# A change to a kernel

A Trainium2 kernel in raw Bass. Each change is traced through the code before it is run; then its result is given, and at the end why.

## The inputs

From the reference program:

~~~python
kernel_name = 'mk_flamingo_gated_d2_seqx_r8_71bb53'
~~~

The reference program's inputs, by name, type and shape:

~~~text
x: float32 [16, 64, 512]
ctx_1024: float32 [16, 64, 128]
_lenS2: int32 [16]
mask_SxS2_ff0: float32 [64, 64]
g_xattn: float32 [2]
g_ffn: float32 [2]
L0_xattn_L_sy: float32 [64, 64]
L0_xattn_L_gy_w: float32 [64, 128]
L0_xattn_L_gy_b: float32 [64]
L0_xattn_L_yy_w: float32 [512, 64]
L0_xattn_L_yy_b: float32 [512]
L0_xattn_L_ys: float32 [256, 512]
L0_xattn_L_ss: float32 [256, 64]
L0_xattn_L_gs_w: float32 [256, 128]
L0_xattn_L_gs_b: float32 [256]
L0_xattn_Wa_s: float32 [64, 64]
L0_xattn_Wa_h: float32 [64, 128]
L0_xattn_ba: float32 [64]
L0_xattn_conv_w: float32 [10, 1, 101]
L0_xattn_Wa_f: float32 [64, 10]
L0_xattn_va: float32 [64]
L0_ffn_gate_w: float32 [16, 512]
L0_ffn_bias: float32 [16]
L0_ffn_Wg: float32 [16, 256, 512]
L0_ffn_Wu: float32 [16, 256, 512]
L0_ffn_Wd: float32 [16, 512, 256]
L0_ffn_Sg: float32 [256, 512]
L0_ffn_Su: float32 [256, 512]
L0_ffn_Sd: float32 [512, 256]
L1_ffn_gate_w: float32 [16, 512]
L1_ffn_w_gate_up: float32 [16, 256, 512]
L1_ffn_w_down: float32 [16, 512, 128]
L1_ffn_shared_w_gate_up: float32 [1024, 512]
L1_ffn_shared_w_down: float32 [512, 512]
~~~

## The kernel

This version passes the check below. Parts that the changes do not touch are left out, as marked.

~~~python
from contextlib import ExitStack
import numpy as np
import concourse.bass as bass
from concourse import mybir
ALU = mybir.AluOpType
# ... lines 6 to 11 stand in the diff
P = 128
B, L, H = 16, 64, 512
T, D, HS = 64, 128, 64
A, FCH, KW = 64, 10, 101
NTOK = B * L
NT = NTOK // P
HC = H // P
PAD = 13
KWP = KW + 2 * PAD
NU = T // 2
# ... lines 22 to 38 stand in the diff
NEG = -1e30
def constants():
    p = np.arange(P)
    cols = {
        "ident": np.eye(P),
        "dmask": (p[:, None] // B == np.arange(8)[None, :]),
        "bsel": (p[:, None] % B == np.arange(B)[None, :]),
        "bdmask": (p[:, None] // T == np.arange(B)[None, :] // 8),
        "tcount": np.broadcast_to(np.arange(T)[None, :], (P, T)),
        "half": np.full((P, 2 * NT), -0.5),
# ... lines 49 to 63 left out
def build(nc, a, out, stage):
    _, where = constants()
    with ExitStack() as ctx:
        def sb(name, shape, dt=F32):
            return ctx.enter_context(nc.sbuf_tensor(name, shape, dt))
# ... lines 69 to 72 left out
        bank = [ps(f"bank{i}") for i in range(8)]
        const = sb("const", [P, sum(n for _, n in where.values())])
        def cn(name, rows=P):
            at, n = where[name]
            return const[0:rows, at:at + n]
        ident = cn("ident")
        xres = sb("xres", [P, NT, H])
        hid = sb("hid", [P, NT, H])
        hidT = sb("hidT", [P, HC, NTOK])
# ... lines 82 to 90 left out
        maskb = sb("maskb", [B, T])
        lys = sb("lys", [P, HC, 4 * HS])
        lss = sb("lss", [HS, 4 * HS])
        lgs = sb("lgs", [D, 4 * HS])
        gsb = sb("gsb", [HS, 4])
        wasT = sb("wasT", [HS, 2, A])
        wahT = sb("wahT", [D, A])
        bacol = sb("bacol", [P, 1])
        convp = sb("convp", [FCH, KWP])
        wafT = sb("wafT", [FCH, A])
        va2 = sb("va2", [P, 2])
        lgyT = sb("lgyT", [D, HS])
        lsyT = sb("lsyT", [HS, HS])
# ... lines 104 to 126 stand in the diff
        pact = sb("pact", [P, NU * B])
        th = sb("th", [P, NU * B])
# ... lines 129 to 138 stand in the diff
        lb = sb("lb", [HS, B])
        tc = sb("tc", [HS, B])
# ... lines 141 to 148 stand in the diff
        ga = [sb(f"ga{i}", [P, 256]) for i in range(2)]
# ... lines 150 to 157 stand in the diff
        sc2 = sb("sc2", [P, NT, E])
        smax = sb("smax", [P, NT])
        top8 = sb("top8", [P, NT, 8])
        idx8 = sb("idx8", [P, NT, 8], U32)
        idxf = sb("idxf", [P, NT * KM])
        onehot = sb("onehot", [P, NT * KM, E])
        ohs = sb("ohs", [P, NT * KM, E])
# ... lines 165 to 191 left out
        hd = [nc.dram_tensor(f"hid_d{m}", [NTOK, H], F32).ap() for m in range(2)]
        yd = [nc.dram_tensor(f"y_d{m}", [mo.NB * P, H], F32).ap() for m, mo in enumerate(MOES)]
        amask = sb("amask", [P, T])
        ctxD = sb("ctxD", [P, B, D])
        qb = [sb(f"qb{i}", [P, R * L]) for i in range(2)]
        kb = [sb(f"kb{i}", [P, G, T]) for i in range(2)]
        vb = [sb(f"vb{i}", [P, P]) for i in range(2)]
        sm = [sb(f"sm{i}", [P, G, T]) for i in range(2)]
        amax = [sb(f"amax{i}", [P, G]) for i in range(2)]
# ... lines 201 to 217 stand in the diff
                  (lys[:, :, :], a["lysT"]), (lss[:, :], a["lssT"]), (lgs[:, :], a["lgsT"]), (gsb[:, :], a["gsb"]),
                  (wasT[:, 0, :], a["wasT"]), (wasT[:, 1, :], a["wasT"]), (wahT[:, :], a["wahT"]), (bacol[0:A, :], a["ba"]),
                  (bacol[A:P, :], a["ba"]), (wafT[:, :], a["wafT"]),
                  (lgyT[:, :], a["lgyT"]), (lsyT[:, :], a["lsyT"]), (gyb[:, :], a["gyb"]), (yyT[:, :], a["yyT"]),
                  (gates_g[:, :], a["gg"]), (gw[:, :, :, :], a["gw"]), (bias0[:, :], a["bias0"]),
                  (amask[0:T, :], a["amask"]), (amask[T:P, :], a["amask"]),
                  (ctxD[0:T, :, :], a["ctxD"]), (ctxD[T:P, :, :], a["ctxD"])]
        NW = len(WLOADS) + 3
        @block.sync
        def _(sp):
            for i in range(NT):
                sp.dma_start(xres[:, i, :], a["x"][i * P:(i + 1) * P, :]).then_inc(s["x_in"], 16)
            for dst, src in WLOADS:
                sp.dma_start(dst, src).then_inc(s["w_in"], 16)
            sp.wait_ge(s["init_rdy"], 1)
            sp.dma_start(convp[:, PAD:PAD + KW], a["convw"]).then_inc(s["w_in"], 16)
            sp.dma_start(va2[0:A, 1:2], a["va"]).then_inc(s["w_in"], 16)
            sp.dma_start(va2[A:P, 0:1], a["va"]).then_inc(s["w_in"], 16)
            sp.wait_ge(s["comb_rdy"], 1)
            sp.dma_start(comb_d[0:KWP, :], comb[0:KWP, :]).then_inc(s["comb_st"], 16)
            sp.wait_ge(s["comb_st"], 16)
            windows = bass.AP(comb_d.tensor, 0, [[A, T], [1, T * A]])
            for half in range(2):
                sp.dma_start(tr_f[half * T:(half + 1) * T, :], windows).then_inc(s["toep_in"], 16)
            def mixture(m):
                mo = MOES[m]
# ... lines 244 to 252 stand in the diff
                    sp.wait_ge(s["hid_rdy"], (2 * m + 1) * NT + i + 1)
                    sp.dma_start(hd[m][i * P:(i + 1) * P, :], hid[:, i, :]).then_inc(q("hid_st"), 16)
                sp.wait_ge(q("eb_rdy"), 1)
                sp.wait_ge(q("sh_o"), NT * mo.shared)
# ... lines 257 to 278 stand in the diff
                sp.wait_ge(s["f1_yg_used"], MOES[1].K * (i + 1))
                sp.dma_start(out[i * P:(i + 1) * P, :], xres[:, i, :]).then_inc(s["out_done"], 16)
            sp.wait_ge(s["out_done"], 16 * NT)
        @block.vector
        def _(v):
            ch = [0]
            def link(ins):
                ch[0] += 1
                ins.then_inc(s["dchain"], 1)
                v.wait_ge(s["dchain"], ch[0])
            v.memset(convp[:, :], 0.0)
# ... lines 290 to 297 stand in the diff
            v.memset(alr[:, :], 0.0).then_inc(s["alT_rdy"], 1)
            v.memset(alr2[:, :], 0.0).then_inc(s["s_rdy"], 1)
            def layernorm_stats():
                for i in range(NT):
                    ins = v.bn_stats(stats[:, i, :], xres[:, i, :])
                link(ins)
# ... lines 304 to 306 left out
                v.tensor_scalar(vareps[:, :], mv[:, :, 1], EPS, None, ALU.add).then_inc(s["stat_rdy"], 1)
            def layernorm_apply(n):
                v.wait_ge(s["rstd_rdy"], n)
                if n >= 3:
                    v.wait_ge(s["f0_hid_st"], 16 * NT)
                for i in range(NT):
                    src, dst = xres[:, i, :], hid[:, i, :]
                    if n == 3:
                        src = src.rearrange("p (g r d) -> p g r d", g=G, r=R)
                        dst = dst.rearrange("p (r g d) -> p g r d", g=G, r=R)
                    v.tensor_scalar(dst, src, mv[:, i, 0:1], rstd[:, i:i + 1], ALU.subtract,
                                    ALU.mult).then_inc(s["hid_rdy"], 1)
            def transposed(n):
                for i in range(NT):
                    v.wait_ge(s["tr_rdy"], (n - 1) * NT + i + 1)
                    src = bank[i % 2][:, :].rearrange("p (c t) -> p c t", c=HC)
                    if n == 3:
                        dst = hidT[:, :, :].rearrange("p c t -> p (c t)").rearrange(
# ... lines 325 to 327 left out
                        ins.then_inc(s["tr_used"], 1)
                    else:
                        v.tensor_copy(hidT[:, :, i * P:(i + 1) * P], src).then_inc(s["tr_used"], 1)
            v.wait_ge(s["x_in"], 16 * NT)
# ... lines 332 to 334 left out
            v.wait_ge(s["w_in"], 16 * NW)
# ... lines 336 to 339 left out
            for g in (0, 1, 3):
                v.tensor_scalar(lss[:, g * HS:(g + 1) * HS], lss[:, g * HS:(g + 1) * HS], 0.5, None, ALU.mult)
            link(v.memset(nmax[:, :], 0.0))
            v.tensor_scalar(maskb[:, :], cn("tcount", B), lens_f[:, 0:1], NEG, ALU.is_ge, ALU.mult).then_inc(s["w_ready"], 1)
            for n in range(8):
                g, hf = n // 2, n % 2
                v.wait_ge(s["pre_mm"], n + 1)
                v.tensor_scalar(pre[:, hf * 32:(hf + 1) * 32, g, :],
                                bank[n % 2][0:HS, :].rearrange("p (l b) -> p l b", b=B), gsb[:, g:g + 1],
                                2.0 if g == 2 else 1.0, ALU.add, ALU.mult).then_inc(s["pre_used"], 1)
# ... lines 350 to 357 stand in the diff
            v.tensor_tensor(ctx3[:, 2, :], ctxr[:, :], ctx3[:, 1, :], ALU.subtract).then_inc(s["ctx_rest"], 1)
            v.wait_ge(s["toep_hi"], 1)
            v.tensor_tensor(tr_f[T:P, :], tr_f[T:P, :], toepA[T:P, :], ALU.subtract).then_inc(s["toep_rest"], 1)
# ... lines 361 to 381 stand in the diff
                                cn("dmask").unsqueeze(1).unsqueeze(3).broadcast_to([P, 4, 8, 2]),
                                ALU.mult).then_inc(s["x_rdy"], 1)
                v.wait_ge(s["eb_rdy"], l + 1)
# ... lines 385 to 403 stand in the diff
                clink(v.scalar_tensor_tensor(lb[:, :], tg[:, 1, :], 1.0, c2[:, :], ALU.add, ALU.mult))
                v.scalar_tensor_tensor(c2[:, :], lb[:, :], 0.5, la[:, :], ALU.mult, ALU.add).then_inc(s["c2_rdy"], 1)
                v.wait_ge(s["tc_rdy"], l + 1)
                v.wait_ge(s["shist_rdy"], l + 1)
                v.scalar_tensor_tensor(s2[:, :], tg[:, 3, :], 1.0, tc[:, :], ALU.add, ALU.mult).then_inc(s["s_rdy"], 1)
                assert k[0] == PER
            ch[0] += L * PER
            for i in range(NT):
                v.wait_ge(s["y_mm"], i + 1)
                ins = v.scalar_tensor_tensor(xres[:, i, :], bank[i % 2][:, :], gates_g[:, 0:1], xres[:, i, :], ALU.mult,
                                             ALU.add)
                ins.then_inc(s["x1_rdy"], 1)
            v.wait_ge(s["x1_rdy"], NT)
            link(v.tensor_scalar(halfg[:, :], gates_g[:, :], 0.5, None, ALU.mult))
            def route(m):
                mo = MOES[m]
                K, NB, NK = mo.K, mo.NB, NT * mo.K
                q = lambda n: s[f"{mo.tag}_{n}"]
                g_ffn = gates_g[:, 2 + m:3 + m]
                if m == 0:
                    v.wait_ge(q("act_done"), 1)
# ... lines 425 to 427 left out
                else:
                    v.wait_ge(q("logit_mm"), 1)
# ... lines 430 to 472 left out
                v.tensor_scalar(ebi[:, 0:NB], ebf[:, 0:NB], float(E - 1), None, ALU.min).then_inc(q("eb_rdy"), 1)
# ... lines 474 to 498 left out
            def shared(m):
# ... lines 500 to 507 left out
                    v.tensor_tensor(zb[p_][:, :], ga[p_][:, :], hb[:, 256:512], ALU.mult).then_inc(q("sh_z"), 1)
                def outer(n):
                    p_ = n % 2
                    v.wait_ge(q("sh_zt"), n + 1)
                    v.tensor_copy(zT[p_][:, :, :], bank[2][:, 0:256].rearrange("p (c t) -> p c t", c=2)).then_inc(q("sh_ztr"), 1)
                    v.wait_ge(q("sh_o"), n + 1)
                    i = n % NT
                    if n >= NT:
                        v.wait_ge(q("sh_x"), n - NT + 1)
                    v.scalar_tensor_tensor(xres[:, i, :], bank[3 + p_][:, :], halfg[:, 2 + m:3 + m], xres[:, i, :],
                                           ALU.mult, ALU.add).then_inc(q("sh_x"), 1)
# ... lines 519 to 523 left out
            def experts(m):
                mo = MOES[m]
                I, IC = mo.I, mo.IC
                q = lambda n: s[f"{mo.tag}_{n}"]
                base = ch[0]
                def inner(b):
                    v.wait_ge(q("th_rdy"), b.n + 1)
                    v.scalar_tensor_tensor(ga[b.par][:, 0:I], gth[b.par][:, 0:I], 1.0, bank[2 + b.par][:, 0:I], ALU.add,
                                           ALU.mult).then_inc(s["dchain"], 1)
                    v.wait_ge(s["dchain"], base + 1 + b.n)
                    v.tensor_tensor(zb[b.par][:, 0:I], ga[b.par][:, 0:I], bank[2 + b.par][:, I:2 * I], ALU.mult).then_inc(q("z_rdy"), 1)
                def outer(b):
                    v.wait_ge(q("zt_mm"), b.n + 1)
                    v.tensor_copy(zT[b.par][:, 0:IC, :], bank[4][:, 0:I].rearrange("p (c t) -> p c t", c=IC)).then_inc(q("zt_rdy"), 1)
                def step(b, first=False):
                    if not first:
# ... lines 540 to 548 stand in the diff
                ch[0] += mo.NB
            def combine(m):
                mo = MOES[m]
                q = lambda n: s[f"{mo.tag}_{n}"]
                v.wait_ge(q("sh_x"), NT * mo.shared)
                for n in range(NT * mo.K):
                    i, k = n // mo.K, n % mo.K
                    v.wait_ge(q(f"yg_in{n % NYG}"), 16 * (n // NYG + 1))
                    if k > 0:
                        v.wait_ge(q("yg_used"), n)
                    ins = v.scalar_tensor_tensor(xres[:, i, :], yrow[n % NYG][:, :], wk[:, i, k:k + 1], xres[:, i, :],
                                                 ALU.mult, ALU.add)
                    ins.then_inc(q("yg_used"), 1)
                v.wait_ge(q("yg_used"), NT * mo.K)
            def attention():
                base = ch[0]
                def scores(n, par):
                    v.wait_ge(s["as_mm"], n + 1)
                    v.wait_ge(s["aexp_rdy"], n + 1)
                    sb_ = bank[par][:, :].rearrange("p (g t) -> p g t", g=G)
                    v.tensor_tensor(sm[par][:, :, :], sb_, amask[:, :].unsqueeze(1).broadcast_to([P, G, T]),
                                    ALU.add).then_inc(s["smx_rdy"], 1)
                    v.wait_ge(s["smx_rdy"], n + 1)
                    v.tensor_reduce(amax[par][:, :], sm[par][:, :, :], AX.X, ALU.max).then_inc(s["dchain"], 1)
                    v.wait_ge(s["dchain"], base + 1 + n)
                    v.tensor_tensor(sm[par][:, :, :], sm[par][:, :, :], amax[par][:, :].unsqueeze(2).broadcast_to([P, G, T]),
                                    ALU.subtract).then_inc(s["am_rdy"], 1)
                def norm(n, par, b, rp):
                    v.wait_ge(s["ao_mm"], n + 5)
                    v.reciprocal(arec[par][:, :], bank[4 + par][:, P:2 * P]).then_inc(s["ao_used"], 1)
                    v.wait_ge(s["ao_used"], 2 * n + 5)
                    dst = attT[:, :, :].rearrange("p r (l b) -> p b r l", b=B)[:, bass.ds(b, 1), 2 * rp:2 * rp + 2, :]
                    v.tensor_tensor(dst, bank[4 + par][:, 0:P].rearrange("p (x r l) -> p x r l", x=1, r=2),
                                    arec[par][:, :].rearrange("p (x r l) -> p x r l", x=1, r=2), ALU.mult).then_inc(s["ao_used"], 1)
                def step(n, q_, b, first=False, last=False):
                    if not last:
                        scores(n, q_ % 2)
                    if not first:
                        norm(n - 2, q_ % 2, b - 1, q_ % 2)
                N = 2 * B
                v.sem_inc(s["ao_used"], 4)
# ... lines 590 to 624 left out
        def _(g):
            def rstds(n):
                g.wait_ge(s["stat_rdy"], n)
                g.tensor_tensor(rstd[:, :], vareps[:, :], cn("half")[:, 0:NT], ALU.pow).then_inc(s["rstd_rdy"], 1)
# ... lines 629 to 641 left out
            def gathers(m):
# ... lines 643 to 646 left out
                for b in range(mo.NB):
                    g.wait_ge(q("xt_mm"), b + 1)
                    g.indirect_dma_start(out=xg[b % 2][:, :], out_offset=None, in_=hd[m],
                                         in_offset=bass.IndirectOffsetOnAxis(ap=tli[:, b:b + 1], axis=0)).then_inc(q(f"xg_in{b % 2}"), 16)
                for par in range(2):
                    g.wait_ge(q(f"ob_st{par}"), 16 * (mo.NB // 2 + 2 - par))
                for n in range(NT * mo.K):
                    if n >= NYG:
                        g.wait_ge(q("yg_used"), n - NYG + 1)
                    g.indirect_dma_start(out=yrow[n % NYG][:, :], out_offset=None, in_=yd[m],
                                         in_offset=bass.IndirectOffsetOnAxis(ap=sloti[:, n:n + 1], axis=0)).then_inc(q(f"yg_in{n % NYG}"), 16)
            def attention_operands():
                g.wait_ge(s["tr_used"], 3 * NT)
                qT = hidT[:, :, :].rearrange("p c t -> p (c t)").rearrange("p (b x) -> p b x", b=B)
                def batch(b, par):
                    g.wait_ge(s["ao_mm"], 2 * b + 2)
# ... lines 663 to 665 left out
                    g.tensor_tensor(vb[par][:, :], ctxD[:, bass.ds(b, 1), :].rearrange("p x y -> p (x y)"), cn("vmask"),
                                    ALU.mult).then_inc(s["qkv_rdy"], 1)
# ... lines 668 to 672 left out
            rstds(3)
            attention_operands()
            rstds(4)
            gathers(1)
        @block.scalar
        def _(c):
# ... lines 679 to 691 stand in the diff
                for n in range(4):
# ... lines 693 to 699 stand in the diff
                             scale=0.5).then_inc(s["tg_rdy"], 1)
                c.wait_ge(s["c2_rdy"], l + 1)
                c.activation(tc[:, :], c2[:, :], ACT.Tanh, scale=0.5).then_inc(s["tc_rdy"], 1)
            for n in range(2):
                c.wait_ge(s["yg_mm"], n + 1)
                c.activation(yg[0:HS, n * 512:(n + 1) * 512], bank[2 + n][0:HS, :], ACT.Tanh,
                             bias=gyb[:, 0:1]).then_inc(s["yg_rdy"], 1)
            def mixture(m):
                mo = MOES[m]
                I = mo.I
                q = lambda n: s[f"{mo.tag}_{n}"]
                lg = bank[6][:, 0:NT * E].rearrange("p (i e) -> p i e", e=E)
                if m == 0:
                    c.wait_ge(q("logit_mm"), 1)
                    c.activation(sc[:, :, :], lg, ACT.Tanh, scale=0.5).then_inc(q("act_done"), 1)
                else:
                    c.wait_ge(q("exp_in"), 1)
                    c.activation(sc[:, :, :], sc2[:, :, :], ACT.Exp).then_inc(q("act_done"), 1)
                for n in range(NT * mo.shared):
                    c.wait_ge(q("sh_mm"), n + 1)
                    if n >= 2:
                        c.wait_ge(q("sh_z"), n - 1)
                    c.activation(gth[n % 2][:, :], bank[n % 2][:, 0:256], ACT.Tanh, scale=0.5).then_inc(q("sh_th"), 1)
                def turned(b):
                    c.wait_ge(q("xt_mm"), b.n + 3)
                    c.copy(xgT[b.par][:, :, :], bank[b.par][:, :].rearrange("p (c t) -> p c t", c=HC)).then_inc(q("xt_rdy"), 1)
                def inner(b):
# ... lines 727 to 733 stand in the diff
                    if not last:
                        turned(b.next())
                    if not first:
                        out_(b.next(-1))
                    inner(b)
                for par in range(2):
                    c.sem_inc(q(f"ob_st{par}"), 16)
# ... lines 741 to 749 stand in the diff
            def attention():
                def probs(n, par):
                    c.wait_ge(s["am_rdy"], n + 1)
                    c.activation(ap_[par][:, :], sm[par][:, :, :].rearrange("p g t -> p (g t)"), ACT.Exp).then_inc(s["aexp_rdy"], 1)
                def turned(n, par):
                    c.wait_ge(s["at_mm"], n + 1)
                    c.copy(aT[par][:, :, :], bank[2 + par][:, :].rearrange("p (c t) -> p c t", c=4)).then_inc(s["aT_rdy"], 1)
                def step(n, q_, first=False, last=False):
                    if not last:
                        probs(n, q_ % 2)
                    if not first:
                        turned(n - 1, (q_ + 1) % 2)
                N = 2 * B
                c.sem_inc(s["aexp_rdy"], 2)
# ... lines 764 to 774 left out
        def _(t):
            def turn_hidden(n):
                for i in range(NT):
                    t.wait_ge(s["hid_rdy"], (n - 1) * NT + i + 1)
                    if i >= 2:
                        t.wait_ge(s["tr_used"], (n - 1) * NT + i - 1)
                    for c in range(HC):
                        ins = t.transpose(bank[i % 2][:, c * P:(c + 1) * P], hid[:, i, c * P:(c + 1) * P], ident)
                    ins.then_inc(s["tr_rdy"], 1)
            t.wait_ge(s["w_in"], 16 * NW)
            turn_hidden(1)
            t.wait_ge(s["w_ready"], 1)
            t.wait_ge(s["tr_used"], NT)
            for n in range(8):
                gi, hf = n // 2, n % 2
                if n >= 2:
                    t.wait_ge(s["pre_used"], n - 1)
                for c in range(HC):
                    ins = t.matmul(bank[n % 2][0:HS, :], lys[:, c, gi * HS:(gi + 1) * HS],
                                   hidT[:, c, hf * 512:(hf + 1) * 512], start=(c == 0), stop=(c == HC - 1))
                ins.then_inc(s["pre_mm"], 1)
            for t2 in range(2):
                ins = t.matmul(bank[2][t2 * A:(t2 + 1) * A, :], wahT[:, :], ctxT[:, 1 - t2:T:2, :], start=True, stop=True)
            ins.then_inc(s["enc_mm"], 1)
            t.matmul(bank[3][0:KWP, 0:A], convp[:, :], wafT[:, :], start=True, stop=True).then_inc(s["toep_mm"], 1)
# ... lines 800 to 846 stand in the diff
                t.matmul(bank[2 + n][0:HS, :], lgyT[:, :], ghist[:, n * 32:(n + 1) * 32, :], start=True, stop=False)
                t.matmul(bank[2 + n][0:HS, :], lsyT[:, :], shist[:, n * 32:(n + 1) * 32, :], start=False,
                         stop=True).then_inc(s["yg_mm"], 1)
            for i in range(NT):
                t.wait_ge(s["yg_rdy"], i // 4 + 1)
                if i >= 2:
                    t.wait_ge(s["x1_rdy"], i - 1)
                t.matmul(bank[i % 2][:, :], yg[:, i * P:(i + 1) * P], yyT[:, :], start=True, stop=True).then_inc(s["y_mm"], 1)
            def mixture(m):
                mo = MOES[m]
                I, IC, K, NB = mo.I, mo.IC, mo.K, mo.NB
                q = lambda n: s[f"{mo.tag}_{n}"]
                t.wait_ge(s["tr_used"], (2 * m + 2) * NT)
# ... lines 860 to 863 left out
                ins.then_inc(q("logit_mm"), 1)
                def sh_in(n):
                    h, i, p_ = n // NT, n % NT, n % 2
                    t.wait_ge(q("sw_in"), 32 * mo.shared)
                    if n >= 2:
                        t.wait_ge(q("sh_z"), n - 1)
# ... lines 870 to 872 left out
                    ins.then_inc(q("sh_mm"), 1)
                def sh_turn(n):
                    t.wait_ge(q("sh_z"), n + 1)
# ... lines 876 to 879 left out
                    ins.then_inc(q("sh_zt"), 1)
                def sh_out(n):
                    t.wait_ge(q("sh_ztr"), n + 1)
                    if n >= 2:
                        t.wait_ge(q("sh_x"), n - 1)
# ... lines 885 to 887 left out
                    ins.then_inc(q("sh_o"), 1)
                t.wait_ge(q("route_oh"), 1)
                rhs = msum[:, :, :].rearrange("p i e -> p (i e)")
                t.matmul(bank[7][:, 0:NT * E], cn("before"), rhs, start=True, stop=True)
                t.matmul(bank[7][:, NT * E:2 * NT * E], cn("ones"), rhs, start=True, stop=True).then_inc(q("pos_mm"), 1)
                for n in range(NT * K):
                    t.wait_ge(q("hot_rdy"), n + 1)
                    t.matmul(bank[6][:, 0:2 * NB], lowhot[n % 4][:, :], highhot[n % 4][:, :, 0:NB], start=(n == 0),
                             stop=(n == NT * K - 1)).then_inc(q("hot_mm"), 1)
# ... lines 897 to 901 left out
                        sh_in(n)
                    if n >= 1:
                        sh_out(n - 1)
                def turn(b):
                    t.wait_ge(q(f"xg_in{b.par}"), 16 * (b.h + 1))
                    for c in range(HC):
# ... lines 908 to 917 stand in the diff
                    t.wait_ge(q("z_rdy"), b.n + 1)
                    for c in range(IC):
                        ins = t.transpose(bank[4][:, c * P:(c + 1) * P], zb[b.par][:, c * P:(c + 1) * P], ident)
                    ins.then_inc(q("zt_mm"), 1)
                def outer(b):
# ... lines 923 to 929 stand in the diff
                        turn(b.next())
                    if not first:
                        zturn(b.next(-1))
                    inner(b)
# ... lines 934 to 945 stand in the diff
                outer(Turn(0, NB - 1))
            def attention():
                def scores(n, par, bpar, b, rp):
                    t.wait_ge(s["qkv_rdy"], b + 1)
                    t.matmul(bank[par][:, :], qb[bpar][:, rp * P:(rp + 1) * P], kb[bpar][:, :, :], start=True,
                             stop=True).then_inc(s["as_mm"], 1)
                def turn(n, par):
                    t.wait_ge(s["aexp_rdy"], n + 3)
                    for c in range(4):
                        ins = t.transpose(bank[2 + par][:, c * P:(c + 1) * P], ap_[par][:, c * P:(c + 1) * P], ident)
                    ins.then_inc(s["at_mm"], 1)
                def values(n, par, bpar):
                    t.wait_ge(s["aT_rdy"], n + 1)
                    t.wait_ge(s["ao_used"], 2 * n + 2)
# ... lines 960 to 965 left out
                    ins.then_inc(s["ao_mm"], 1)
                def step(n, q_, b, bq, scr=True, trn=True, val=True):
                    if scr:
                        scores(n, q_ % 2, bq % 2, b, q_ % 2)
                    if trn:
                        turn(n - 1, (q_ + 1) % 2)
                    if val:
                        values(n - 2, q_ % 2, (bq + 1) % 2)
                N = 2 * B
                t.sem_inc(s["ao_mm"], 4)
# ... lines 976 to 996 left out
def up_layout(w):
    n, rows, _ = w.shape
    return w.reshape(n, rows, HC, P).transpose(0, 3, 2, 1)
def down_layout(w):
    n, _, inner = w.shape
# ... lines 1002 to 1049 left out
~~~

## The check

Each version is built for the chip and then run in the instruction-level simulator with its race detector on. The run must end, and the outputs must be finite and agree with the reference within bounds. A version can fail by a data race, a semaphore race, a deadlock, NaN or inf, wrong values, a read of memory that it has not written, or a refusal by the build. The simulator fills memory that was never written with NaN and refuses most reads of bytes that still belong to an earlier tile. The race detector takes semaphore waits and drains, with what follows from them, as order. Queue order serves between TensorE's matmuls and transposes, except in the row-tile case below; on another engine it does not order a compute instruction's write after an earlier compute instruction's read, whatever the distance. It also counts as data races, when nothing orders them, two engines on one PSUM bank and 32-partition quadrant, reads included; two matmuls from different row tiles of one tiling mode into one bank and quadrant; and two Pool instructions in which different Q7 cores both read or both write the same 16 partitions, the cores being counted from each operand's start partition. A wait on an engine's compute instruction covers its earlier compute instructions. Most reads of SBUF or PSUM bytes last written under another tensor's name are refused, padding included.

## Change 1, to the kernel above

~~~diff
--- before.py
+++ after.py
@@ -6,6 +6,7 @@
 ACT = mybir.ActivationFunctionType
 AX = mybir.AxisListType
 F32 = mybir.dt.float32
+F16 = mybir.dt.float16
 BF16 = mybir.dt.bfloat16
 I32 = mybir.dt.int32
 U32 = mybir.dt.uint32
@@ -22,17 +23,20 @@
 E = 16
 G, R, HD = 8, 4, 16
 EPS = 1e-5
+PSCALE = 1024.0
 class Moe:
     def __init__(self, tag, inter, top, shared):
         self.tag, self.I, self.K, self.shared = tag, inter, top, shared
         self.IC = inter // P
         self.NB = NTOK * top // P + E - 1
-        assert self.NB % 2 == 1
+        assert self.NB % 4 == 3
 class Turn:
     def __init__(self, j, c):
-        self.j, self.c, self.par = j, c, c % 2
-        self.n = 2 * j + c
-        self.h = j + c // 2
+        self.j, self.c = j, c
+        self.par, self.slot = c % 2, c % 4
+        self.n = 4 * j + c
+        self.h = 2 * j + c // 2
+        self.q = j + c // 4
     def next(self, d=1):
         return Turn(self.j, self.c + d)
 MOES = [Moe("f0", 256, 4, 1), Moe("f1", 128, 2, 2)]
@@ -104,23 +108,22 @@
         gyb = sb("gyb", [HS, 1])
         yyT = sb("yyT", [HS + 1, H])
         comb = sb("comb", [P, A])
-        tr_f = sb("tr_f", [P, T * A])
-        toep_w = sb("toep_w", [P, T * A])
+        region = sb("region", [P, 3 * 4096])
+        tr_f = region[:, 4096:8192]
+        toep_w = region[:, 0:4096]
         toepA = toep_w[:, 0:2048].bitcast(BF16)
         toepB = toep_w[:, 2048:4096].bitcast(BF16)
         ctx3 = sb("ctx3", [P, 3, 8 * D], BF16)
         ctxr = sb("ctxr", [P, 8 * D])
         comb_d = nc.dram_tensor("comb_d", [P + T, A], F32).ap()
         enc = sb("enc", [P, NU * B])
-        pre_yrow = sb("pre_yrow", [P, L * 4 * B])
-        pre = pre_yrow[0:HS, :].rearrange("p (l g b) -> p l g b", l=L, g=4)
+        pre = region[0:HS, 8192:12288].rearrange("p (l g b) -> p l g b", l=L, g=4)
         ghist = sb("ghist", [D, L, B])
         shist = sb("shist", [HS, L + 1, B])
         prebuf = sb("prebuf", [HS, 4, B])
         s2 = sb("s2", [HS, B])
         c2 = sb("c2", [HS, B])
-        al3 = sb("al3", [P, 3, B], BF16)
-        al2 = sb("al2", [P, B], BF16)
+        al2 = sb("al2", [P, 2, B], F16)
         alr = sb("alr", [P, B])
         alr2 = sb("alr2", [P, B])
         encloc = sb("encloc", [P, NU * B])
@@ -129,10 +132,10 @@
         xexp = sb("xexp", [P, 4, 8, 2])
         nmax = sb("nmax", [B, 1])
         psum_e = sb("psum_e", [B, 1])
-        prob = sb("prob", [B, 2 * T])
+        prob = sb("prob", [B, T])
         rinv = sb("rinv", [B, 1])
         pn = sb("pn", [P, 2 * T])
-        ae = sb("ae", [P, 3, B], BF16)
+        ae = sb("ae", [P, 2, B], F16)
         gT = sb("gT", [D, B])
         tg = sb("tg", [HS, 4, B])
         la = sb("la", [HS, B])
@@ -141,8 +144,8 @@
         yg = sb("yg", [HS + 1, NTOK])
         gw = sb("gw", [P, 2, HC, E])
         bias0 = sb("bias0", [P, E])
-        wbuf1 = [toep_w[:, i * 2048:(i + 1) * 2048].rearrange("p (c n) -> p c n", c=HC) for i in range(2)]
-        wbuf2 = [pre_yrow[:, 2048 + i * 1024:2048 + (i + 1) * 1024].rearrange("p (c n) -> p c n", c=2) for i in range(2)]
+        wbuf1 = [region[:, i * 3072:i * 3072 + 2048].rearrange("p (c n) -> p c n", c=HC) for i in range(4)]
+        wbuf2 = [region[:, i * 3072 + 2048:(i + 1) * 3072].rearrange("p (c n) -> p c n", c=2) for i in range(4)]
         xg = [sb(f"xg{i}", [P, H]) for i in range(2)]
         xgT = [sb(f"xgT{i}", [P, HC, P]) for i in range(2)]
         gth = [sb(f"gth{i}", [P, 256]) for i in range(2)]
@@ -150,8 +153,8 @@
         zb = [sb(f"zb{i}", [P, 256]) for i in range(2)]
         zT = [sb(f"zT{i}", [P, 2, P]) for i in range(2)]
         ob = [sb(f"ob{i}", [P, H]) for i in range(2)]
-        NYG = 4
-        yrow = [pre_yrow[:, i * H:(i + 1) * H] for i in range(NYG)]
+        NYG = 8
+        yrow = [hidT[:, i // 2, (i % 2) * H:(i % 2 + 1) * H] for i in range(NYG)]
         NBM = MOES[0].NB
         KM = MOES[0].K
         sc = sb("sc", [P, NT, E])
@@ -201,17 +204,18 @@
         ap_ = [encloc, pact]
         aT = [x[:, :].rearrange("p (c t) -> p c t", c=4) for x in (enc, th)]
         arec = [sb(f"arec{i}", [P, P]) for i in range(2)]
-        attT = tr_f[:, :].rearrange("p (r t) -> p r t", r=R)
+        attT = region[:, 8192:12288].rearrange("p (r t) -> p r t", r=R)
+        LOC2 = [bank[0], bank[7]]
         LOC, SW, E8, EB, AT, GT, RG = bank[0], bank[1], bank[2], bank[3], bank[4], bank[5], bank[6]
-        names = """x_in w_in dchain achain pchain rstd_rdy hid_rdy tr_rdy tr_used pre_mm pre_used toep_mm comb_rdy comb_st toep_in toep_hi toep_rest ctx_hi ctx_rest alparts_rdy
+        names = """x_in w_in dchain achain  rstd_rdy hid_rdy tr_rdy tr_used pre_mm pre_used toep_mm comb_rdy comb_st toep_in toep_hi toep_rest ctx_hi ctx_rest
         enc_mm enc_used w_ready init_rdy loc_rdy sw_rdy pact_rdy th_rdy e8_rdy x_rdy eb_rdy nmax_rdy p_rdy r_rdy at_rdy ae_rdy
         alT_rdy gt_rdy gT_rdy rg_rdy tg_rdy c2_rdy tc_rdy s_rdy prebuf_rdy ghist_rdy shist_rdy pb_free
-        yg_mm yg_rdy y_mm x1_rdy out_done stat_rdy halfg_rdy
-        qkv_rdy as_mm as_used smx_rdy am_rdy aexp_rdy at_mm aT_rdy ao_mm ao_used attb_mm att_x""".split()
+        yg_mm yg_rdy y_mm x1_rdy out_done stat_rdy
+        qkv_rdy as_mm  smx_rdy am_rdy aexp_rdy at_mm aT_rdy ao_mm ao_used attb_mm att_x""".split()
         for mo in MOES:
-            names += [f"{mo.tag}_{n}" for n in """hid_st logit_mm logit_act act_done exp_in route_oh pos_mm lists_rdy hot_rdy hot_mm hot_used
-            list_rdy eb_rdy w_in0 w_in1 xg_in0 xg_in1 xt_mm xt_rdy h_mm th_rdy a_used z_rdy zt_mm zt_rdy o_mm ob_rdy ob_st0 ob_st1
-            sw_in sh_mm sh_th sh_z sh_zt sh_ztr sh_o sh_x yg_in0 yg_in1 yg_in2 yg_in3 yg_used""".split()]
+            names += [f"{mo.tag}_{n}" for n in """hid_st logit_mm  act_done exp_in route_oh pos_mm  hot_rdy hot_mm
+            list_rdy eb_rdy w_in0 w_in1 w_in2 w_in3 xg_in0 xg_in1 xt_mm xt_rdy h_mm th_rdy  z_rdy zt_mm zt_rdy o_mm ob_rdy ob_st0 ob_st1
+            sw_in sh_mm sh_th sh_z sh_zt sh_ztr sh_o sh_x yg_in0 yg_in1 yg_in2 yg_in3 yg_in4 yg_in5 yg_in6 yg_in7 yg_used""".split()]
         s = {n: sem(n) for n in names}
         block = ctx.enter_context(nc.Block())
         WLOADS = [(const[:, :], a["const"]), (ctxT[:, :, :], a["ctxT"]), (ctxP[:, :, :], a["ctxP"]), (lens_i[:, :], a["lens"]),
@@ -244,9 +248,9 @@
                 q = lambda n: s[f"{mo.tag}_{n}"]
                 for h in range(mo.shared):
                     if m == 0:
-                        sp.wait_ge(s["gt_rdy"], L)
+                        sp.wait_ge(s["loc_rdy"], 2 * L + 1)
                     else:
-                        sp.wait_ge(s["f0_o_mm"], 2 + MOES[0].NB)
+                        sp.wait_ge(s["f0_o_mm"], 4 + MOES[0].NB)
                     sp.dma_start(wbuf1[h][:, :, :], a[f"s1_{m}"][h]).then_inc(q("sw_in"), 16)
                     sp.dma_start(wbuf2[h][:, :, :], a[f"s2_{m}"][h]).then_inc(q("sw_in"), 16)
                 for i in range(NT):
@@ -257,22 +261,23 @@
                 def weights(b):
                     sp.wait_ge(q("o_mm"), b.n + 1)
                     e = sp.value_load(ebi[0:1, bass.ds(b.n, 1)], min_val=0, max_val=E - 1)
-                    sp.dma_start(wbuf1[b.par][:, :, 0:2 * mo.I], a[f"w1_{m}"][bass.ds(e, 1)].rearrange("x p c n -> (x p) c n")).then_inc(q(f"w_in{b.par}"), 16)
-                    sp.dma_start(wbuf2[b.par][:, 0:mo.IC, :], a[f"w2_{m}"][bass.ds(e, 1)].rearrange("x p c n -> (x p) c n")).then_inc(q(f"w_in{b.par}"), 16)
+                    sp.dma_start(wbuf1[b.slot][:, :, 0:2 * mo.I], a[f"w1_{m}"][bass.ds(e, 1)].rearrange("x p c n -> (x p) c n")).then_inc(q(f"w_in{b.slot}"), 16)
+                    sp.dma_start(wbuf2[b.slot][:, 0:mo.IC, :], a[f"w2_{m}"][bass.ds(e, 1)].rearrange("x p c n -> (x p) c n")).then_inc(q(f"w_in{b.slot}"), 16)
                 def store(b):
                     sp.wait_ge(q("ob_rdy"), b.n + 2)
                     sp.dma_start(yd[m][bass.ds(b.n * P, P), :], ob[b.par][:, :]).then_inc(q(f"ob_st{b.par}"), 16)
-                def step(b, last=False):
-                    if not last:
-                        weights(b.next())
+                def step(b, more=True):
+                    if more:
+                        weights(b.next(3))
                     store(b)
-                weights(Turn(0, 0))
+                for c_ in range(3):
+                    weights(Turn(0, c_))
                 step(Turn(0, 0))
-                with sp.Fori(0, (mo.NB - 3) // 2) as j:
-                    step(Turn(j, 1))
-                    step(Turn(j, 2))
-                step(Turn(0, mo.NB - 2))
-                step(Turn(0, mo.NB - 1), last=True)
+                with sp.Fori(0, (mo.NB - 7) // 4) as j:
+                    for c_ in range(1, 5):
+                        step(Turn(j, c_))
+                for n in range(mo.NB - 6, mo.NB):
+                    step(Turn(0, n), more=n + 3 < mo.NB)
             mixture(0)
             mixture(1)
             for i in range(NT):
@@ -290,8 +295,7 @@
             link(v.memset(va2[:, :], 0.0))
             v.memset(s2[:, :], 0.0)
             v.memset(c2[:, :], 0.0)
-            v.memset(al3[:, :, :], 0.0)
-            v.memset(al2[:, :], 0.0)
+            v.memset(al2[:, :, :], 0.0)
             v.memset(pn[:, :], 0.0)
             link(v.memset(yg[HS:HS + 1, :], 1.0))
             v.memset(prebuf[:, 0, 0:1], 0.0).then_inc(s["init_rdy"], 1)
@@ -350,8 +354,9 @@
             v.wait_ge(s["enc_mm"], 1)
             v.tensor_scalar(enc[:, :], bank[2][:, :], bacol[:, 0:1], None, ALU.add).then_inc(s["enc_used"], 1)
             v.wait_ge(s["toep_mm"], 1)
-            v.tensor_copy(comb[0:KWP, :], bank[3][0:KWP, 0:A]).then_inc(s["comb_rdy"], 1)
+            v.tensor_scalar(comb[0:KWP, :], bank[3][0:KWP, 0:A], 1.0 / PSCALE, None, ALU.mult).then_inc(s["comb_rdy"], 1)
             cflat = ctxP[:, :, :].rearrange("p j d -> p (j d)")
+            v.tensor_scalar(cflat, cflat, 1.0 / PSCALE, None, ALU.mult).then_inc(s["ctx_rest"], 1)
             v.wait_ge(s["ctx_hi"], 1)
             v.tensor_tensor(ctxr[:, :], cflat, ctx3[:, 0, :], ALU.subtract).then_inc(s["ctx_rest"], 1)
             v.wait_ge(s["ctx_hi"], 2)
@@ -361,21 +366,24 @@
             v.wait_ge(s["toep_hi"], 2)
             v.tensor_tensor(toepB[T:P, :], tr_f[T:P, :], toepA[T:P, :], ALU.subtract).then_inc(s["toep_rest"], 1)
             base = ch[0]
-            PER = 7
+            PER = 6
             with v.Fori(0, L) as l:
                 k = [0]
                 def clink(ins):
                     k[0] += 1
                     ins.then_inc(s["dchain"], 1)
                     v.wait_ge(s["dchain"], base + l * PER + k[0])
-                v.wait_ge(s["loc_rdy"], l + 1)
-                clink(v.tensor_tensor(encloc[:, :], enc[:, :], LOC[:, :], ALU.add))
-                v.wait_ge(s["sw_rdy"], l + 1)
-                for c in range(4):
-                    sl = slice(c * P, (c + 1) * P)
-                    v.tensor_tensor(pact[:, sl].rearrange("p (u b) -> p u b", b=B),
-                                    encloc[:, sl].rearrange("p (u b) -> p u b", b=B),
-                                    SW[:, 0:B].unsqueeze(1).broadcast_to([P, 8, B]), ALU.add).then_inc(s["pact_rdy"], 1)
+                for half in range(2):
+                    v.wait_ge(s["loc_rdy"], 2 * l + half + 1)
+                    sl = slice(half * 256, (half + 1) * 256)
+                    clink(v.tensor_tensor(encloc[:, sl], enc[:, sl], LOC2[half][:, 0:256], ALU.add))
+                    if half == 0:
+                        v.wait_ge(s["sw_rdy"], l + 1)
+                    for c in (2 * half, 2 * half + 1):
+                        sl = slice(c * P, (c + 1) * P)
+                        v.tensor_tensor(pact[:, sl].rearrange("p (u b) -> p u b", b=B),
+                                        encloc[:, sl].rearrange("p (u b) -> p u b", b=B),
+                                        SW[:, 0:B].unsqueeze(1).broadcast_to([P, 8, B]), ALU.add).then_inc(s["pact_rdy"], 1)
                 v.wait_ge(s["e8_rdy"], l + 1)
                 v.tensor_tensor(xexp[:, :, :, :],
                                 E8[:, 0:8].rearrange("p (c t) -> p c t", c=4).unsqueeze(2).broadcast_to([P, 4, 8, 2]),
@@ -385,19 +393,16 @@
                 v.tensor_reduce(nmax[:, :], EB[0:B, 0:T], AX.X, ALU.max, negate=True).then_inc(s["nmax_rdy"], 1)
                 v.wait_ge(s["p_rdy"], l + 1)
                 clink(v.reciprocal(rinv[:, :], psum_e[:, :]))
-                v.tensor_scalar(pn[0:B, :], prob[:, :], rinv[:, 0:1], 2.0, ALU.mult, ALU.mult).then_inc(s["r_rdy"], 1)
+                v.tensor_scalar(pn[0:B, :].rearrange("p (r t) -> p r t", r=2), prob[:, :].unsqueeze(1).broadcast_to([B, 2, T]),
+                                rinv[:, 0:1], PSCALE, ALU.mult, ALU.mult).then_inc(s["r_rdy"], 1)
                 v.wait_ge(s["at_rdy"], l + 1)
-                clink(v.tensor_copy(al3[:, 0, :], AT[:, 0:B]))
-                clink(v.tensor_tensor(alr[:, :], AT[:, 0:B], al3[:, 0, :], ALU.subtract))
-                clink(v.tensor_copy(al3[:, 1, :], alr[:, :]))
-                clink(v.tensor_tensor(al3[:, 2, :], alr[:, :], al3[:, 1, :], ALU.subtract))
-                v.tensor_tensor(ae[:, :, :], al3[:, :, :], cn("bdmask").unsqueeze(1).broadcast_to([P, 3, B]),
+                clink(v.tensor_copy(al2[:, 0, :], AT[:, 0:B]))
+                clink(v.tensor_tensor(al2[:, 1, :], AT[:, 0:B], al2[:, 0, :], ALU.subtract))
+                v.tensor_tensor(ae[:, :, :], al2[:, :, :], cn("bdmask").unsqueeze(1).broadcast_to([P, 2, B]),
                                 ALU.mult).then_inc(s["ae_rdy"], 1)
-                v.tensor_copy(al2[0:T, :], al3[0:T, 2, :])
-                v.tensor_copy(al2[T:P, :], al3[T:P, 0, :]).then_inc(s["alT_rdy"], 1)
                 v.wait_ge(s["gt_rdy"], l + 1)
                 v.wait_ge(s["ghist_rdy"], l + 1)
-                v.tensor_reduce(gT[:, :], GT[:, 0:3 * B].rearrange("p (s b) -> p b s", s=3), AX.X,
+                v.tensor_reduce(gT[:, :], GT[:, 0:2 * B].rearrange("p (s b) -> p b s", s=2), AX.X,
                                 ALU.add).then_inc(s["gT_rdy"], 1)
                 v.wait_ge(s["tg_rdy"], l + 1)
                 v.scalar_tensor_tensor(la[:, :], tg[:, 0, :], 1.0, tg[:, 2, :], ALU.add, ALU.mult)
@@ -540,9 +545,9 @@
                         outer(b.next(-1))
                     inner(b)
                 step(Turn(0, 0), first=True)
-                with v.Fori(0, (mo.NB - 3) // 2) as j:
-                    step(Turn(j, 1))
-                    step(Turn(j, 2))
+                with v.Fori(0, (mo.NB - 3) // 4) as j:
+                    for c_ in range(1, 5):
+                        step(Turn(j, c_))
                 step(Turn(0, mo.NB - 2))
                 step(Turn(0, mo.NB - 1))
                 outer(Turn(0, mo.NB - 1))
@@ -679,13 +684,12 @@
             c.preload_act_table(ACT.Tanh)
             c.wait_ge(s["w_in"], 16 * NW)
             c.activation(gates_g[:, :], gates_g[:, :], ACT.Tanh).then_inc(s["achain"], 1)
+            c.wait_ge(s["ctx_rest"], 1)
             c.copy(ctx3[:, 0, :], ctxP[:, :, :].rearrange("p j d -> p (j d)")).then_inc(s["ctx_hi"], 1)
-            c.wait_ge(s["ctx_rest"], 1)
+            c.wait_ge(s["ctx_rest"], 2)
             c.copy(ctx3[:, 1, :], ctxr[:, :]).then_inc(s["ctx_hi"], 1)
             c.wait_ge(s["toep_in"], 32)
             c.copy(toepA[:, :], tr_f[:, :]).then_inc(s["toep_hi"], 1)
-            c.wait_ge(s["toep_hi"], 1)
-            c.copy(toepB[0:T, :], toepA[0:T, :]).then_inc(s["achain"], 1)
             c.wait_ge(s["toep_rest"], 1)
             c.copy(toepA[T:P, :], tr_f[T:P, :]).then_inc(s["toep_hi"], 1)
             with c.Fori(0, L) as l:
@@ -693,7 +697,7 @@
                     c.wait_ge(s["pact_rdy"], 4 * l + n + 1)
                     c.activation(th[:, n * P:(n + 1) * P], pact[:, n * P:(n + 1) * P], ACT.Tanh).then_inc(s["th_rdy"], 1)
                 c.wait_ge(s["nmax_rdy"], l + 1)
-                c.activation(prob[:, :], EB[0:B, 0:2 * T], ACT.Exp, bias=nmax[:, 0:1],
+                c.activation(prob[:, :], EB[0:B, 0:T], ACT.Exp, bias=nmax[:, 0:1],
                              accum_out=psum_e[:, :]).then_inc(s["p_rdy"], 1)
                 c.wait_ge(s["rg_rdy"], l + 1)
                 c.activation(tg[:, :, :], RG[0:HS, 0:4 * B].rearrange("p (g b) -> p g b", g=4), ACT.Tanh,
@@ -727,7 +731,7 @@
                     c.wait_ge(q("h_mm"), b.n + 1)
                     c.activation(gth[b.par][:, 0:I], bank[2 + b.par][:, 0:I], ACT.Tanh, scale=0.5).then_inc(q("th_rdy"), 1)
                 def out_(b):
-                    c.wait_ge(q("o_mm"), b.n + 3)
+                    c.wait_ge(q("o_mm"), b.n + 5)
                     c.wait_ge(q(f"ob_st{b.par}"), 16 * (b.h + 1))
                     c.mul(ob[b.par][:, :], bank[5][:, :], 0.5).then_inc(q("ob_rdy"), 1)
                 def step(b, first=False, last=False):
@@ -741,9 +745,9 @@
                 c.sem_inc(q("ob_rdy"), 1)
                 turned(Turn(0, 0))
                 step(Turn(0, 0), first=True)
-                with c.Fori(0, (mo.NB - 3) // 2) as j:
-                    step(Turn(j, 1))
-                    step(Turn(j, 2))
+                with c.Fori(0, (mo.NB - 3) // 4) as j:
+                    for c_ in range(1, 5):
+                        step(Turn(j, c_))
                 step(Turn(0, mo.NB - 2))
                 step(Turn(0, mo.NB - 1), last=True)
                 out_(Turn(0, mo.NB - 1))
@@ -800,47 +804,52 @@
             t.wait_ge(s["pre_used"], 8)
             t.wait_ge(s["enc_used"], 1)
             t.wait_ge(s["comb_rdy"], 1)
-            t.wait_ge(s["ctx_rest"], 2)
+            t.wait_ge(s["ctx_rest"], 3)
             t.wait_ge(s["toep_rest"], 2)
-            t.wait_ge(s["achain"], 2)
             t.transpose(bank[7][0:B, 0:B], ident[0:B, 0:B], ident[0:B, 0:B]).then_inc(s["pb_free"], 1)
+            def locations(us):
+                for u in us:
+                    w = slice((NU - 1 - u) * P, (NU - u) * P)
+                    dst = LOC2[u // 16][:, (u % 16) * B:(u % 16 + 1) * B]
+                    t.matmul(dst, toepA[:, w], al2[:, 0, :], start=True, stop=False)
+                    t.matmul(dst, toepA[:, w], al2[:, 1, :], start=False, stop=False)
+                    ins = t.matmul(dst, toepB[T:P, w], al2[T:P, 0, :], start=False, stop=True)
+                return ins
+            t.wait_ge(s["alT_rdy"], 1)
+            locations(range(0, 16)).then_inc(s["loc_rdy"], 1)
             with t.Fori(0, L) as l:
-                t.wait_ge(s["alT_rdy"], l + 1)
-                for u in range(NU):
-                    w = slice((NU - 1 - u) * P, (NU - u) * P)
-                    for k, (part, m) in enumerate([(toepA, al3[:, 0, :]), (toepA, al3[:, 1, :]), (toepB, al2[:, :])]):
-                        ins = t.matmul(LOC[:, u * B:(u + 1) * B], part[:, w], m, start=(k == 0), stop=(k == 2))
-                ins.then_inc(s["loc_rdy"], 1)
+                locations(range(16, NU)).then_inc(s["loc_rdy"], 1)
                 t.wait_ge(s["prebuf_rdy"], l + 1)
                 t.wait_ge(s["s_rdy"], l + 1)
                 t.matmul(SW[:, 0:B], wasT[:, :, :].rearrange("p r a -> p (r a)"), s2[:, :], start=True,
                          stop=True).then_inc(s["sw_rdy"], 1)
-                t.matmul(RG[0:HS, 0:4 * B], ident[0:HS, 0:HS], prebuf[:, :, :].rearrange("p g b -> p (g b)"), start=True, stop=False)
-                for g in range(4):
-                    ins = t.matmul(RG[0:HS, g * B:(g + 1) * B], lss[:, g * HS:(g + 1) * HS], s2[:, :], start=False, stop=False)
-                ins.then_inc(s["pb_free"], 1)
-                t.matmul(EB[0:B, 0:2 * T], ident[0:B, 0:B], maskb[:, :].unsqueeze(1).broadcast_to([B, 2, T]), start=True, stop=False)
+                t.matmul(EB[0:B, 0:T], ident[0:B, 0:B], maskb[:, :], start=True, stop=False)
                 for n in range(4):
                     t.wait_ge(s["th_rdy"], 4 * l + n + 1)
                     ins = t.matmul(E8[:, 2 * n:2 * n + 2], th[:, n * P:(n + 1) * P], va2[:, :], start=True, stop=True)
                 ins.then_inc(s["e8_rdy"], 1)
                 t.wait_ge(s["x_rdy"], l + 1)
-                t.matmul(EB[0:B, 0:2 * T], cn("bsel"),
-                         xexp[:, :, :, :].rearrange("p c u t -> p (c u t)").unsqueeze(1).broadcast_to([P, 2, T]), start=False,
+                t.matmul(EB[0:B, 0:T], cn("bsel"), xexp[:, :, :, :].rearrange("p c u t -> p (c u t)"), start=False,
                          stop=True).then_inc(s["eb_rdy"], 1)
+                t.matmul(RG[0:HS, 0:4 * B], ident[0:HS, 0:HS], prebuf[:, :, :].rearrange("p g b -> p (g b)"), start=True, stop=False)
+                for g in range(4):
+                    ins = t.matmul(RG[0:HS, g * B:(g + 1) * B], lss[:, g * HS:(g + 1) * HS], s2[:, :], start=False, stop=False)
+                ins.then_inc(s["pb_free"], 1)
                 t.wait_ge(s["r_rdy"], l + 1)
                 t.transpose(AT[:, 0:P], pn[:, :], ident).then_inc(s["at_rdy"], 1)
                 t.wait_ge(s["ae_rdy"], l + 1)
                 for j in range(8):
                     for k in range(3):
-                        ins = t.matmul(GT[:, 0:3 * B].rearrange("p (s b) -> p s b", s=3)[:, :, j:B:8],
+                        ins = t.matmul(GT[:, 0:2 * B].rearrange("p (s b) -> p s b", s=2)[:, :, j:B:8],
                                        ctx3[:, k, j * D:(j + 1) * D], ae[:, :, j:B:8], start=(k == 0), stop=(k == 2))
                 ins.then_inc(s["gt_rdy"], 1)
+                locations(range(0, 6))
                 t.wait_ge(s["gT_rdy"], l + 1)
                 for g in range(4):
                     ins = t.matmul(RG[0:HS, g * B:(g + 1) * B], lgs[:, g * HS:(g + 1) * HS], gT[:, :], start=False,
                                    stop=(g == 3))
                 ins.then_inc(s["rg_rdy"], 1)
+                locations(range(6, 16)).then_inc(s["loc_rdy"], 1)
             t.wait_ge(s["ghist_rdy"], L + 1)
             t.wait_ge(s["shist_rdy"], L)
             for n in range(2):
@@ -908,10 +917,10 @@
                         ins = t.transpose(bank[b.par][:, c * P:(c + 1) * P], xg[b.par][:, c * P:(c + 1) * P], ident)
                     ins.then_inc(q("xt_mm"), 1)
                 def inner(b):
-                    t.wait_ge(q(f"w_in{b.par}"), 32 * (b.h + 1))
+                    t.wait_ge(q(f"w_in{b.slot}"), 32 * (b.q + 1))
                     t.wait_ge(q("xt_rdy"), b.n + 1)
                     for c in range(HC):
-                        ins = t.matmul(bank[2 + b.par][:, 0:2 * I], xgT[b.par][:, c, :], wbuf1[b.par][:, c, 0:2 * I], start=(c == 0),
+                        ins = t.matmul(bank[2 + b.par][:, 0:2 * I], xgT[b.par][:, c, :], wbuf1[b.slot][:, c, 0:2 * I], start=(c == 0),
                                        stop=(c == HC - 1))
                     ins.then_inc(q("h_mm"), 1)
                 def zturn(b):
@@ -923,7 +932,7 @@
                     t.wait_ge(q("zt_rdy"), b.n + 1)
                     t.wait_ge(q("ob_rdy"), b.n + 1)
                     for c in range(IC):
-                        ins = t.matmul(bank[5][:, :], zT[b.par][:, c, :], wbuf2[b.par][:, c, :], start=(c == 0), stop=(c == IC - 1))
+                        ins = t.matmul(bank[5][:, :], zT[b.par][:, c, :], wbuf2[b.slot][:, c, :], start=(c == 0), stop=(c == IC - 1))
                     ins.then_inc(q("o_mm"), 1)
                 def step(b, first=False, last=False):
                     if not last:
@@ -934,12 +943,12 @@
                     if not first:
                         outer(b.next(-1))
                 t.sem_inc(q("xt_mm"), 2)
-                t.sem_inc(q("o_mm"), 2)
+                t.sem_inc(q("o_mm"), 4)
                 turn(Turn(0, 0))
                 step(Turn(0, 0), first=True)
-                with t.Fori(0, (NB - 3) // 2) as j:
-                    step(Turn(j, 1))
-                    step(Turn(j, 2))
+                with t.Fori(0, (NB - 3) // 4) as j:
+                    for c_ in range(1, 5):
+                        step(Turn(j, c_))
                 step(Turn(0, NB - 2))
                 step(Turn(0, NB - 1), last=True)
                 zturn(Turn(0, NB - 1))
~~~

### Trace

1. Hunks in order.
- F16, PSCALE = 1024; `Turn` gains `slot` and `q`; assert NB % 4 == 3.
- One `region` [P, 12288] replaces tr_f, toep_w and pre_yrow. al3 goes; al2 and ae become [P, 2, B] fp16; prob becomes [B, T].
- wbuf1/wbuf2 get four slots of 3072 columns; eight yrow slots move into hidT; attT moves to region 8192:12288.
- LOC is split over banks 0 and 7 (`LOC2`). Semaphores change: w_in2/3 and yg_in4..7 are added, several names dropped.
- SP: new shared-weight waits, weight prefetch three ahead.
- Vector: scaled comb and ctxP, PER = 6, two halves, two fp16 parts. Scalar: ctx_rest counts, toepB[0:T] copy removed, prob width, o_mm + 5.
- Tensor: `locations`, RG matmuls moved, EB width, K=64 toepB matmul, o_mm seed 4, expert loops by four.

2. Space. 3 * 4096 floats equals the three old 4096-column tensors. al3, ae and prob shrink. The printed semaphore lists drop four general names, and per Moe drop four and add six: net zero.

3. Turn arithmetic. n = 4j + c, h = 2j + c//2 = n//2, q = j + c//4 = n//4, slot = n % 4. NB is 32 + 15 = 47 and 16 + 15 = 31, both 3 mod 4. Compute engines: step 0, then 44/4 = 11 trips for n = 1..44, then 45 and 46. SP: step 0, 40/4 = 10 trips for 1..40, then 41..46, with loads while n + 3 < 47; the loads reach 46. For NB = 31: 1..24, then 25..30. All blocks are covered once.

4. Weight slots. `weights(b)` waits o_mm >= n + 1, with seed 4. Blocks 0..3 pass on the seed. Block 4, slot 0, needs 5, which is outer(0), the last reader of wbuf2[0]. Block 43 needs 44, which is outer(39), also slot 3. Each load adds 32 to its slot's semaphore and tensor waits 32 * (q + 1): block 4 needs 64. The next pair on that slot cannot issue before tensor has passed that wait, so no early engine completions fill another block's count. Scalar `out_` waits n + 5 = seed + n + 1. Mixture 1 waits 4 + 47, all of f0.

5. Does three-ahead prefetch deadlock? SP at step b waits for outer(b-1), then stores b. outer(b-1) needs ob_rdy >= b, meaning out_(b-2), which needs an older store already issued. inner(b) needs weights b, issued in step b-3. At b = 1: weights(4) waits for outer(0), which tensor runs in its step 1 after inner(1), whose weights are loaded. No cycle.

6. Region lifetimes. toep_w 0:4096, tr_f 4096:8192, pre 8192:12288 are disjoint. The f0 shared load fills 0:3072, inside the toeplitz parts. It waits `loc_rdy >= 2 * L + 1`: one initial increment plus two per trip, so it means the last `locations(range(6, 16))`. Slots 1 to 3 cover tr_f and pre; their loads wait for eb_rdy and sh_o, downstream of the recurrence. The f1 shared loads cover 0:6144 while attT is 8192:12288: disjoint. The f1 expert slots 2 and 3 overlap attT, but SP first waits for hid_rdy of layernorm 4 and f1 eb_rdy, which follow attention. attT's first vector write follows ao_mm from tensor after its f0 expert reads. All bytes carry the name `region`.

7. yrow in hidT. i//2 = 0..3 and two halves of 512 exactly tile [4, 1024]. Could a gather overwrite hidT before the shared experts read it? Gathers wait for all ob_st counts, so for the stores, ob_rdy and o_mm, all after tensor's logits and sh_in. Next, transposed(3) overwrites bytes read by combine; queue order on Vector would not order this, but combine ends with `v.wait_ge(q("yg_used"), NT * mo.K)`. Gather 8 waits yg_used >= 1 before reusing slot 0; the semaphore for slot 0 needs 32 at n = 8. Correct.

8. ctx setup. Vector scaling gives ctx_rest 1; Scalar waits 1, copies, gives ctx_hi 1; Vector waits for that before reading cflat, so the same-engine read is ordered through Scalar. ctxr gives 2, ctx3 part 2 gives 3, tensor waits 3. The achain wait leaves with its copy: toepB[0:T] is no longer read, only `toepB[T:P, w]`, written by Vector with toep_rest 2.

9. Loop at l = 0, 1, 63. Half 0 waits loc_rdy 1, 3, 127; half 1 waits 2, 4, 128. The initial call makes 1, trip l makes 2l+2 then 2l+3. clinks: encloc two, rinv one, al2 two, lb one = 6 = PER.
Bank 0 is rewritten after ae_rdy l+1, later than Vector's clinked read. Bank 7 is rewritten in the next trip, later still. Vector reading bank 0 meets tensor on bank 7; the gT reduction on bank 5 meets tensor on bank 0. No shared bank.

10. al2 has lost its per-trip alT_rdy. The initial wait covers the zero memset. Later, locations(0..5) follows `t.wait_ge(s["ae_rdy"], l + 1)`, whose instruction follows both clinked al2 writes. Locations 16..31 of the next trip read the same al2; Vector rewrites it only after that trip's at_rdy, later on tensor. ae is safe likewise.

11. Row tiles. toepB uses rows 64..127 after full-row matmuls into one bank. These are different tiling modes, and no rows 0..63 tile of the 64-row mode writes banks 0 or 7 nearby (SW is bank 1, RG bank 6). The bank 7 setup transpose uses 16 rows, another mode. The check names only different row tiles of one mode. Each u opens with start=True and closes before the next; the Trainium skill's PSUM page says first_mm clears bits, not data, so finished columns stay.

12. RG and EB. RG opens after eb_rdy, adds lss, then lgs in bank 6; s2 is overwritten only after tc_rdy, behind rg_rdy. pb_free comes later in the trip but before the next prebuf_rdy wait. EB is [16, 64], and xexp flattens to 4*8*2 = 64. The Exp sum is now single, so factor 2 becomes PSCALE.

13. Values. pn holds 1024 p, at most about 1024, inside fp16. hi + lo gives about 22 bits; the toeplitz parts and ctx are divided by 1024 exactly. toepA*(hi + lo) + A3*hi drops only A3*lo. GT sums two columns over three ctx parts: complete. Scale cancels in both products.

14. Legality. bf16 stationary with fp16 moving: the Trainium skill does not say whether the pair is refused; both are 2-byte non-fp32 types. K=64 operands both start at partition 64. SP's `value_load` calls rise from 5 to 11 per mixture; register limits of the builder are not shown. Left-out Pool recurrence lines could wait on alT_rdy; nothing printed shows it.

15. Weighing. No counted wait, slot or bank fails. The riskiest new access is locations(0..5) reading al2 without its own semaphore, closed by the ae_rdy wait. What remains is mixed 16-bit operands and register use at build. The forecast is a pass.

Verdict before the run: it passes the check (chance of passing: 80 in 100).

### Result

The version passed the check.

## Why change 1 passed

A near version failed with a data race:

~~~text
RaceCondition: Single-core race (core 0)
WRITE(region) without proper synchronization with prior op WRITE(region) that updates f1_sw_in to 48, but this WRITE only waited on f1_sw_in >= 0. The prior op is SDMA packets on HWDGE queue of SP (qSPDynamicHW) engines 0,1,2,3,4,5,6,7,8,9,10,11,12,13,14,15 (#192 on engine 0).
Prior Instruction I-426 :  SP DMACopy wait:S[f0_o_mm]>=51 out=[dt.float32@region_set+3072:[[12288, 128], [1, 2048]]] in=[dt.float32@in_s1_1_set+262144:[[2048, 128], [1, 2048]]] queue=qSPDynamicHW mode=Copy oob_is_err=True cce_op=AluOpType.bypass single_packet=False ant_dge_precooked=True  update:S[f1_sw_in]+=16
[cut]
~~~

From that version to this one:

~~~diff
--- before.py
+++ after.py
@@ -205,5 +205,5 @@
         aT = [x[:, :].rearrange("p (c t) -> p c t", c=4) for x in (enc, th)]
         arec = [sb(f"arec{i}", [P, P]) for i in range(2)]
-        attT = tr_f[:, :].rearrange("p (r t) -> p r t", r=R)
+        attT = region[:, 8192:12288].rearrange("p (r t) -> p r t", r=R)
         LOC2 = [bank[0], bank[7]]
         LOC, SW, E8, EB, AT, GT, RG = bank[0], bank[1], bank[2], bank[3], bank[4], bank[5], bank[6]
~~~

The easiest place to break was the single `region`, which now holds `attT` as well as four weight slots. SP issues the f1 shared loads early, after only `sp.wait_ge(s["f0_o_mm"], 4 + MOES[0].NB)`, which is 51. They fill columns 0:3072 and 3072:6144, and nothing printed makes attention wait for them: tensor's wait on `q("sw_in")` stands in the f1 mixture. So attention's buffer must lie elsewhere, and `attT = region[:, 8192:12288]` puts it there.

The near version had `attT = tr_f[:, :]`, columns 4096:8192. Its message names the DMA at `region_set+3072` with 2048 columns, 3072:5120, which takes f1_sw_in to 48. That is the second head's `wbuf1`, and it shares 4096:5120 with that `attT`. The later write is cut from the message; likely it is Vector's `norm` write into `attT`, with no wait on f1_sw_in. The only differing line is the `attT` line.

Before the change `tr_f` was its own tensor, so the alias was harmless. The new place does overlap f1 expert slots 2 and 3, but those loads wait for the f1 `hid_rdy` and `eb_rdy`, after attention. The deciding rule, from the check: TensorE's matmuls and transposes aside, two writes to the same bytes need an order by semaphore waits or drains, or what follows from them.

On a chip. No chip run of this version is shown, and a pass in the simulator leaves that open.

The trace in hindsight. The forecast was right. Step 6 decided it: it set the f1 shared loads at 0:6144 against `attT` at 8192:12288 and ordered the overlapping expert slots. The recounts hold: 11 and 10 trips, o_mm 44 for block 43, six clinks, 5 to 11 `value_load` calls, and a semaphore total that nets to zero. Step 14 left open, among others, bf16 with fp16 operands and the extra register loads; the result settles both for this build and simulator only. It also shows that no left-out Pool line hangs on the dropped per-trip `alT_rdy` increments. Step 12's remark on `pb_free` and `prebuf_rdy` rested on left-out lines; it is settled only by the pass.

To carry over. When separate buffers are merged into one region with new slot offsets, recompute the columns of every remaining alias and compare them with each prefetch that can be in flight then, above all one whose issue wait lies before the alias's phase.
